# A change to a kernel

A Trainium2 kernel in raw Bass. Each change is traced through the code before it is run; then its result is given, and at the end why.

## The inputs

From the reference program:

~~~python
kernel_name = 'mk_gnn_preln_d2_gnn_r8_7c23f2'
~~~

The reference program's inputs, by name, type and shape:

~~~text
x: float32 [1250, 512]
src: int32 [20000]
dst: int32 [20000]
edge_attr_64: float32 [20000, 64]
L0_gnn_eps: float32 []
L0_gnn_W1: float32 [512, 1024]
L0_gnn_b1: float32 [1024]
L0_gnn_g1: float32 [1024]
L0_gnn_be1: float32 [1024]
L0_gnn_W2: float32 [1024, 512]
L0_gnn_b2: float32 [512]
L0_gnn_g2: float32 [512]
L0_gnn_be2: float32 [512]
L1_gnn_W1: float32 [1088, 512]
L1_gnn_b1: float32 [512]
L1_gnn_W2: float32 [512, 512]
L1_gnn_b2: float32 [512]
L1_gnn_W3: float32 [1024, 512]
L1_gnn_b3: float32 [512]
L1_gnn_W4: float32 [512, 512]
L1_gnn_b4: float32 [512]
L1_gnn_gamma: float32 [512]
L1_gnn_beta: float32 [512]
~~~

## The kernel

This version passes the check below. Parts that the changes do not touch are left out, as marked.

~~~python
from contextlib import ExitStack
import concourse.bass as bass
from concourse import mybir
ALU = mybir.AluOpType
ACT = mybir.ActivationFunctionType
F32 = mybir.dt.float32
F32R = mybir.dt.float32r
F16 = mybir.dt.float16
I16 = mybir.dt.int16
I32 = mybir.dt.int32
AX = mybir.AxisListType
P = 128
NODES, DIM, HID0, EDGE_DIM = 1250, 512, 1024, 64
EDGES = 20000
NT = -(-NODES // P)
NP = NT * P
KD = DIM // P
KH = HID0 // P
# ... lines 19 to 27 left out
KEYS = NT * DW
# ... lines 29 to 31 left out
SLOT = 3
# ... lines 33 to 37 left out
BLOCKS = 4
BW = NP // BLOCKS
LN_EPS = BN_EPS = 1e-5
Z_MAX = 20.0
SQ_SCALE = 2.0 ** 33
SQ_BACK = 2.0 ** -66
# ... lines 44 to 49 stand in the diff
def gnn_kernel(nc, x, src_cols, dst_cols, dst_rows, edge_attr_t, eps, cols, rows, w01, w02,
               w1, w2, w3, w4, out):
    ctx = ExitStack()
    with ctx:
        place = [nc.sbuf_base + (-nc.sbuf_base) % 64]
        def sb(name, shape, dt=F32, at=None):
            size = 2 if dt in (F16, I16) else 4
            for n in shape[1:]:
                size *= n
            if at is None:
                at = place[0]
                place[0] += size + (-size) % 32
            return nc.alloc_sbuf_tensor_at(name, shape, dt, offset=at), at + size + (-size) % 32
        X, _ = sb("x_nodes", [P, NT, DIM])
        h_at = place[0]
        H, agg_at = sb("h_nodes", [P, NT, DIM])
        AGG, _ = sb("agg_nodes", [P, NT, DIM])
        t1_at = place[0]
        T1, _ = sb("act_t", [P, KD, NP])
        h1t_at = place[0]
        H1T, _ = sb("hidden_t", [P, KH, NP])
        wa_at = place[0]
        WA, wb_at = sb("weights_a", [P, 2 * KD, DIM])
# ... lines 73 to 75 left out
        W2_HI, _ = sb("w2_hi", [P, KD, DIM], F32R)
        W2_LO, _ = sb("w2_lo", [P, KD, DIM], F32R)
        WE_HI, _ = sb("we_hi", [P, DIM], F32R)
        WE_LO, w2_end = sb("we_lo", [P, DIM], F32R)
        b2_at = place[0]
        B2_R, _ = sb("b2_parts", [P, DIM], F32R)
        ONES_R, _ = sb("ones", [P, P], F32R)
        rows_at = place[0]
        ROWS, _ = sb("rows", [P, 5, DIM])
        IDENT, _ = sb("ident", [P, P])
        SRC, _ = sb("src", [P, TILES], I32)
        DST, _ = sb("dst", [P, TILES], I32)
        REL_G, _ = sb("dst_in_group", [P, TILES])
        FROM_LOW, _ = sb("from_low", [P, GROUPS])
        BELOW_LOW, _ = sb("below_low", [P, GROUPS])
        RANGE, _ = sb("tile_range", [1, R_WORDS * GROUPS], I32)
        MIN_ROW, _ = sb("lowest_row", [1, HALVES * GROUPS], I32)
        ANY, _ = sb("any_more", [1, HALVES + 1], I32)
# ... lines 94 to 100 stand in the diff
        NBIAS, _ = sb("ln_bias", [P, NT])
        RSTD, _ = sb("rstd", [P, NT])
        TMP, _ = sb("tmp", [P, 5, NT])
        SCALE, _ = sb("bn_scale", [P, KH])
        SHIFT, _ = sb("bn_shift", [P, KH])
        EPS1, _ = sb("eps1", [P, 1])
        CONST, _ = sb("consts", [P, 2])
        PLACE, _ = sb("partition", [P, 1])
        iota_at = place[0]
        IOTA, _ = sb("iota", [P, NP])
        W4, at = sb("w4", [P, KD, DIM], at=iota_at)
        XWORK_0, at = sb("mish3_work_0", [P, 2, BW], at=at)
        XWORK_1, _ = sb("mish3_work_1", [P, 2, BW], at=b2_at)
        XWORK = (XWORK_0[:, :, :], XWORK_1[:, :, :])
        assert max(place[0], at) <= nc.sbuf_usable_end
        DST_G, at = sb("dst_groups", [GROUPS, GROUP * P], I32, at=t1_at)
        RNG_G, at = sb("range_groups", [GROUPS, R_WORDS], I32, at=at)
        LOHI, at = sb("lowest_highest", [GROUPS, 2], I32, at=at)
        LOW2, at = sb("lowest_of_half", [GROUPS, HALVES], at=at)
        SPREAD, at = sb("lowest_on_diagonal", [GROUPS, GROUPS, HALVES], at=at)
        HIGH2, at = sb("highest_of_half", [GROUPS, HALVES], I32, at=at)
        MULTI, at = sb("past_window", [GROUPS, 1], I32, at=at)
        SPAN, at = sb("span", [GROUPS, HALVES], at=at)
        PASSED, at = sb("stretches_passed", [GROUPS, HALVES, MORE_MAX], at=at)
        NEG_DW, at = sb("minus_stretches", [P, MORE_MAX + 1], at=at)
        RANGES_I, at = sb("ranges_int", [P, GROUPS, R_WORDS], I32, at=at)
        RANGES, at = sb("ranges", [P, GROUPS, R_WORDS], at=at)
        WINDOW, at = sb("in_window", [P, GROUPS], at=at)
        DSTF, at = sb("dst_f", [P, TILES], at=at)
        NEXT_G, at = sb("in_next_g", [P, TILES], at=at)
        SRC_I, at = sb("src_parts_int", [P, 2, TILES], I32, at=at)
        SRC_F, at = sb("src_parts", [P, 2, TILES], at=at)
        KEY, at = sb("key", [P, TILES], at=at)
        NEG_KEY, at = sb("minus_key", [P, TILES], at=at)
        NEG_LO, at = sb("minus_src_low", [P, TILES], at=at)
        WIDE_KEY, at = sb("wide_key", [P, TILES], at=at)
        REL_MIN, at = sb("dst_from_lowest", [P, TILES], at=at)
        assert at <= h1t_at
        LO_F, HI_F = SRC_F[:, 0, :], SRC_F[:, 1, :]
        COUNTS, at = sb("edge_counts", [P, NT, AW], I16, at=h1t_at)
        A_LO, at = sb("counts_lo", [P, 2, NP], F32R, at=at)
        assert at <= h1t_at + 4 * KH * NP
        KHOT, at = sb("key_onehot", [P, SLOT, MADE, KEYS], F16, at=wa_at)
        SHOT, at = sb("src_onehot", [P, SLOT, MADE, P], F16, at=at)
        ABS_D, at = sb("distances", [P, 2, KEYS + P], F16, at=at)
        HOTS_A, at = sb("both_onehots", [P, SLOT, KEYS + P], F16, at=at)
        XKHOT, at = sb("key_onehot_extra", [P, 2, KEYS], F16, at=at)
        XSHOT, at = sb("src_onehot_extra", [P, 2, P], F16, at=at)
        IOTA_H, at = sb("iota_half", [P, KEYS], F16, at=at)
        IOTA_K, at = sb("iota_wide_key", [P, NT, DW], at=at)
        assert at <= w2_end
        A_HI, at = sb("counts_hi", [P, 2, NP], F32R, at=wb_at)
        DIAG, at = sb("counts_diagonal", [P, 2, P], at=at)
        assert at <= w2_at
        H0_HI, _ = sb("h0_hi", [P, NT, DIM], F32R, at=agg_at)
        H0_LO, _ = sb("h0_lo", [P, NT, DIM], F32R, at=h_at)
        W2_RAW, WE_RAW = AGG[:, 0:KD, :], AGG[:, KD, :]
        W01_LO, _ = sb("w01_lo", [P, KD, HID0], F32R, at=wa_at)
        W01_HI, at = sb("w01_hi", [P, KD, HID0], F32R, at=w2_at)
        assert at <= w2_end
        W02_LO, _ = sb("w02_lo", [P, KH, DIM], F32R, at=wb_at)
        W02_HI, at = sb("w02_hi", [P, KH, DIM], F32R, at=agg_at)
        assert at <= t1_at
        Z0_HI, _ = sb("z0_t_hi", [P, KD, NP], F32R, at=t1_at)
# ... lines 165 to 168 left out
        H1_LO, _ = sb("hidden_lo", [P, KH, NP], F32R, at=h1t_at)
# ... lines 170 to 173 left out
        HT_HI, _ = sb("h_t_hi", [P, KD, NP], F32R, at=t1_at)
        HT_LO, _ = sb("h_t_lo", [P, KD, NP], F32R, at=h1t_at + 4 * KD * NP)
        W1_LO, _ = sb("w1_lo", [P, 2 * KD, DIM], F32R, at=wa_at)
        W1_HI, _ = sb("w1_hi", [P, 2 * KD, DIM], F32R, at=wb_at)
        PST, _ = sb("p_stage", [P, NT, DIM], at=h1t_at)
        EA, at = sb("mish1_work", [P, KD, PW], at=t1_at)
        EB, at = sb("mish2_work", [P, 2, DIM], at=at)
        HF, at = sb("h_full", [P, KD, PW], at=at)
        MSG, at = sb("message", [P, 2, DIM], at=at)
        MSG_HI, at = sb("message_hi", [P, 2, DIM], F32R, at=at)
        assert at <= h1t_at
        GP, at = sb("gather_pq", [P, 2 * SLOTS, DIM], at=h1t_at)
        AT_RAW, at = sb("edge_attr", [P, 2, PW], at=at)
        AT_R, at = sb("edge_attr_parts", [P, 2, PW], F32R, at=at)
        assert at <= h1t_at + 4 * KD * NP
        H_HI, at = sb("h_hi", [P, 2, KD, PW], F32R, at=h1t_at + 4 * KD * NP)
        H_LO, at = sb("h_lo", [P, 2, KD, PW], F32R, at=at)
        MSG_LO, at = sb("message_lo", [P, 2, DIM], F32R, at=at)
        assert at <= h1t_at + 4 * KH * NP
        HN_HI, _ = sb("hn_t_hi", [P, KD, NP], F32R, at=t1_at)
        HN_LO, _ = sb("hn_t_lo", [P, KD, NP], F32R, at=h1t_at)
        AG_HI, _ = sb("agg_t_hi", [P, KD, NP], F32R, at=h1t_at + 4 * KD * NP)
        AG_LO, at = sb("agg_t_lo", [P, KD, NP], F32R, at=w2_at)
        assert at <= w2_end
        W3_HI, _ = sb("w3_hi", [P, 2 * KD, DIM], F32R, at=wa_at)
        W3_LO, _ = sb("w3_lo", [P, 2 * KD, DIM], F32R, at=wb_at)
        UT, _ = sb("u_t", [P, KD, NP], at=agg_at)
        BANKS = ctx.enter_context(nc.psum_tensor("banks", [P, 8, 512], F32))
        Z1, SEG, Z2 = BANKS[:, 0:2, :], BANKS[:, 2:4, :], BANKS[:, 4:8, :]
        TR = BANKS[:, 0:4, :]
# ... lines 204 to 216 left out
        pool_const, dve_const, dve_chain = (sem(n) for n in ("pool_const", "dve_const", "dve_chain"))
        var_ready, std_ready, h_ready = (sem(n) for n in ("var_ready", "std_ready", "h_ready"))
# ... lines 219 to 224 left out
        norm_done, scale_ready, drow_in, r2_moved, rows_in = (sem(n) for n in
            ("norm_done", "scale_ready", "drow_in", "r2_moved", "rows_in"))
        gat1 = [sem(f"gathered1_{j}") for j in range(SLOTS)]
        hot_ready, seg_done, agg_done = sem("hot_ready"), sem("seg_done"), sem("agg_done")
        xhot_ready, xseg_done, xagg_done = sem("xhot_ready"), sem("xseg_done"), sem("xagg_done")
        tr_done = sem("tr_done")
        w3_hi, w3_lo, ag_hi, ag_lo, hn_hi, hn_lo = (sem(n) for n in
            ("w3_hi_made", "w3_lo_made", "ag_hi_made", "ag_lo_made", "hn_hi_made", "hn_lo_made"))
        mm_done, mm_moved = sem("mm_done"), sem("mm_moved")
        bn_ready, bn_applied = sem("bn_ready"), sem("bn_applied")
        w01_hi, w01_lo, w02_hi, w02_lo, w1_hi, w1_lo = (sem(n) for n in
            ("w01_hi_made", "w01_lo_made", "w02_hi_made", "w02_lo_made", "w1_hi_made", "w1_lo_made"))
        z0_hi, z0_lo, h1_hi, h1_lo, ht_hi, ht_lo = (sem(n) for n in
            ("z0_hi_made", "z0_lo_made", "h1_hi_made", "h1_lo_made", "ht_hi_made", "ht_lo_made"))
        q_moved, p_stored, q_stored = sem("q_moved"), sem("p_stored"), sem("q_stored")
# ... lines 240 to 252 left out
        def range_words(row, word, n):
            return RANGE[0:1, bass.ds(R_WORDS * row + word, n)]
        def live(s):
# ... lines 256 to 266 stand in the diff
        LOW_BANK = XBANK + 1
        Z0_PARTS = [((0, 3, 0, 0, 512), (0, 4, 0, 512, 512), (0, 5, 0, 1024, 256),
                     (1, 5, 256, 1024, 256), (1, 6, 0, 0, 512), (1, 7, 0, 512, 512)),
# ... lines 270 to 273 left out
        MM_1 = 0
        FREE = 4
        MM_2 = BLOCKS * KH
        MM_PQ = MM_2 + BLOCKS * KD
        TABLE_STORED = 16 * NT
        @block.sync
        def _(sp):
            sp.dma_start(DST_G[:, :], dst_rows.rearrange("(g t) e -> g (t e)", t=GROUP)).then_inc(drow_in, 16)
            sp.dma_start(SRC[:, :], src_cols).then_inc(idx_in, 16)
# ... lines 283 to 305 left out
            for nt in range(NT):
                sp.wait_ge(mm_moved, FREE + MM_PQ + nt + 1)
                sp.dma_start(p_tab[nt * P:(nt + 1) * P, :], PST[:, nt, :]).then_inc(p_stored, 16)
            sp.wait_ge(p_stored, TABLE_STORED)
            for j in range(2):
                sp.dma_start(AT_RAW[:, j, :], edge_attr_t[j, :, :]).then_inc(attr_in[j], 16)
            for nt in range(NT):
                sp.wait_ge(q_moved, nt + 1)
                sp.dma_start(q_tab[nt * P:(nt + 1) * P, :], AGG[:, nt, :]).then_inc(q_stored, 16)
            def attributes(i, pairs=2):
                for j in range(pairs):
                    sp.wait_ge(attr_ready, 2 * i + j - 1)
                    sp.dma_start(AT_RAW[:, j, :], edge_attr_t[bass.ds(2 * i + j, 1), :, :]
                                 .rearrange("o p e -> (o p) e")).then_inc(attr_in[j], 16)
            with sp.Fori(1, 1 + 2 * KD) as i:
                attributes(i)
                sp.dma_start(WB[:, bass.ds(i - 1, 1), :].rearrange("p o n -> p (o n)"),
                             w3[bass.ds((i - 1) * P, P), :]).then_inc(w3_in, 16)
# ... lines 324 to 330 stand in the diff
                sp.wait_ge(out_ready, nt + 1)
                sp.dma_start(out[nt * P:nt * P + n, :], H[0:n, nt, :]).then_inc(out_stored, 16)
            sp.wait_ge(out_stored, 16 * NT)
        @block.gpsimd
        def _(pool):
            nc.gpsimd.iota(NEG_DW[:, :], [[-DW, MORE_MAX + 1]], base=0, channel_multiplier=0,
                           allow_small_or_imprecise_dtypes=True).then_inc(pool_const, 1)
            nc.gpsimd.iota(IOTA[:, :], [[1, NP]], base=0, channel_multiplier=0,
# ... lines 339 to 341 left out
            nc.gpsimd.iota(IOTA_K[:, :, :], [[2048, NT], [1, DW]], base=0, channel_multiplier=0,
                           allow_small_or_imprecise_dtypes=True).then_inc(pool_const, 1)
            nc.gpsimd.memset(IDENT[:, :], 0.0).then_inc(pool_const, 1)
            pool.wait_ge(pool_const, 5)
            nc.gpsimd.affine_select(out=IDENT[:, :], in_=IDENT[:, :], compare_op=ALU.not_equal, fill=1.0,
                                    base=0, pattern=[[-1, P]], channel_multiplier=1).then_inc(pool_const, 1)
            nc.gpsimd.iota(PLACE[:, :], [[0, 1]], base=0, channel_multiplier=1,
                           allow_small_or_imprecise_dtypes=True).then_inc(pool_const, 1)
            def src_hots(n):
                if n >= SLOT:
                    pool.wait_ge(counted, n - SLOT + 1)
                for j in range(MADE):
                    t = GROUP * n + j
                    ins = nc.gpsimd.tensor_scalar(SHOT[:, n % SLOT, j, :], IOTA[:, 0:P], LO_F[:, t:t + 1], None, ALU.is_equal)
                ins.then_inc(src_hot, 1)
# ... lines 357 to 361 left out
            for done, part in enumerate((H0_HI, H0_LO)):
                for nt in range(NT):
                    if done:
                        pool.wait_ge(x_added, 16 * NT)
                    nc.gpsimd.dma_start(X[:, nt, :], part[:, nt, :].bitcast(F32), accum_op=ALU.add).then_inc(x_added, 16)
            pool.wait_ge(x_added, 32 * NT)
            pool.wait_ge(w02_in, 16 * KD)
# ... lines 369 to 376 stand in the diff
                if s >= SLOTS:
                    pool.wait_ge(z1_done, s - SLOTS + 1)
                for k in range(2):
# ... lines 380 to 382 left out
            def gather_q(s):
                j = s % SLOTS
                pool.wait_ge(gat1[j], 64 * (s // SLOTS) + 32)
                for k in range(2):
                    nc.gpsimd.indirect_dma_start(
                        GP[:, 2 * j + k, :], None, q_tab[:, :],
                        bass.IndirectOffsetOnAxis(ap=DST[:, 2 * s + k:2 * s + k + 1], axis=0),
                        compute_op=ALU.add).then_inc(gat1[j], 16)
# ... lines 391 to 407 left out
        def _(pe):
# ... lines 409 to 417 left out
            def segment_sum(bank, hots, rows):
                for j, (hot, row) in enumerate(zip(hots, rows)):
                    mm = pe.matmul(bank, hot, row, start=(j == 0), stop=(j == len(hots) - 1))
# ... lines 421 to 429 left out
            def count_edges(bank, sources, keys):
                for j, (source, key) in enumerate(zip(sources, keys)):
                    mm = pe.matmul(BANKS[:, bank, 0:KEYS], source, key, start=(j == 0), stop=(j == len(keys) - 1))
# ... lines 433 to 461 left out
            def z0_terms(w, c, part, a, h, first, last):
                f, bank, col, node, n = part
                return pe.matmul(BANKS[:, bank, col:col + n], h[:, c, f * P:(f + 1) * P], a[:, node:node + n],
                                 start=(first and c == 0 and col == 0), stop=(last and c == NT - 1), skip_group_check=True)
            pe.wait_ge(h0_lo, NT)
            for w, parts in enumerate(Z0_PARTS):
                for c in range(NT):
# ... lines 469 to 471 left out
                    for part in parts:
                        if w == 1 and c == 0 and part[1] in (3, 4):
                            pe.wait_ge(z0_lo, part[1] - 2)
                        z0_terms(w, c, part, high, H0_HI, True, False)
                        z0_terms(w, c, part, high, H0_LO, False, False)
                    pe.wait_ge(a_lo, m + 1)
                    for part in parts:
# ... lines 479 to 496 stand in the diff
                    for n, (w, a) in enumerate(((0, 1), (1, 0), (0, 0))):
                        mm = pe.matmul(bank, weights[w][:, k, o * P:(o + 1) * P], acts[a](k)[:, nodes],
                                       start=(k == 0 and n == 0), stop=(k == kn - 1 and n == 2), skip_group_check=True)
                    return mm
                for k in range(kn):
                    pe.wait_ge(ready, count(k))
                    for b in range(BLOCKS):
                        if k == 0:
                            pe.wait_ge(mm_moved, base + b + 1)
                        mm = terms(k, 0, b)
# ... lines 507 to 537 stand in the diff
                pe.wait_ge(gat1[slot], gathered)
                for b in range(2):
                    if after(s, 1):
                        pe.wait_ge(h_full[b], s)
                    for c in (2 * b, 2 * b + 1):
                        for k in range(2):
                            pe.matmul(Z1v[:, c, k * P:(k + 1) * P], GP[:, 2 * slot + k, c * P:(c + 1) * P],
                                      IDENT[:, :], is_transpose=True, skip_group_check=True,
                                      start=(c == 2 * b and k == 0), stop=False)
                    pe.wait_ge(attr_ready, s + 1)
                    for c in (2 * b, 2 * b + 1):
                        for w in (WE_HI, WE_LO):
                            mm = pe.matmul(Z1v[:, c, :], w[:, c * P:(c + 1) * P], AT_R[:, j, :],
                                           skip_group_check=True, start=False, stop=(w is WE_LO and c == 2 * b + 1))
                mm.then_inc(z1_done, 1)
            def z2(s, j, k):
# ... lines 554 to 564 left out
                for c in range(KD):
                    mm = pe.matmul(at, H_LO[:, j, c, e], W2_HI[:, c, :], start=False, stop=(c == KD - 1))
# ... lines 567 to 569 left out
            def segment1(s, j, last):
                pe.wait_ge(msg_lo, s + 1)
                for n, row in enumerate(MSG_ROWS):
                    mm = pe.matmul(SEG[:, 0, :], ONEHOT[:, j, n // 2, :], row, start=(j == 0 and n == 0), stop=(last and n == 3))
# ... lines 574 to 592 left out
            with pe.Fori(1, EDGE_PAIRS // SLOTS) as i:
                for j in range(SLOTS):
                    edge_step(SLOTS * i + j, j, 64 * (i + 1), 2 * i + (j - 4) // 2)
            for s in range(EDGE_PAIRS - EDGE_PAIRS % SLOTS, EDGE_PAIRS + 4):
# ... lines 597 to 604 stand in the diff
            with pe.Fori(0, BLOCKS) as b:
                for o in range(KD):
                    pe.wait_ge(u_ready, UPAIRS * b + o // 2 + 1)
                    for k in range(2 * KD):
                        high, low = (HN_HI, HN_LO) if k < KD else (AG_HI, AG_LO)
                        for n, (w, a) in enumerate(((W3_HI, low), (W3_LO, high), (W3_HI, high))):
                            mm = pe.matmul(Z2[:, o, 0:BW], w[:, k, o * P:(o + 1) * P], a[:, k % KD, bass.ds(b * BW, BW)],
                                           start=(k == 0 and n == 0), stop=(k == 2 * KD - 1 and n == 2))
                    mm.then_inc(mm_done, 1)
            pe.wait_ge(w4_in, 16)
            for nt in range(NT):
                pe.wait_ge(u_ready, UPAIRS + UPAIRS * (((nt + 1) * P - 1) // BW + 1))
                if nt >= 2:
                    pe.wait_ge(y_moved, nt - 1)
                for k in range(KD):
                    mm = pe.matmul(SEG[:, nt % 2, :], UT[:, k, nt * P:(nt + 1) * P], W4[:, k, :],
                                   start=(k == 0), stop=(k == KD - 1))
                mm.then_inc(y_done, 1)
        @block.scalar
        def _(act):
            def normalise(target, source, func, base, done):
                for g, (a, b) in enumerate(LN_GROUPS):
                    act.wait_ge(var_ready, base + g + 1)
                    nc.scalar.activation(TMP[:, 4, a:b], LN_MV[:, a:b, 1], ACT.Sqrt, bias=CONST[:, 1:2]).then_inc(std_ready, 1)
                    act.wait_ge(scale_ready, ln_groups[0] + 1)
                    ln_groups[0] += 1
                    for nt in range(a, b):
# ... lines 632 to 643 stand in the diff
                def apply(o):
                    act.wait_ge(bn_ready, var - VAR_BN1 + o + 1)
                    nc.scalar.activation(target[:, o, :], target[:, o, :], ACT.Relu, bias=SHIFT[:, o:o + 1],
                                         scale=SCALE[:, o:o + 1]).then_inc(bn_applied, 1)
                for o in range(on):
                    for b in range(BLOCKS):
                        act.wait_ge(mm_done, base + BLOCKS * o + b + 1)
                        nc.scalar.activation(target[:, o, b * BW:(b + 1) * BW], Z2[:, b, 0:BW], ACT.Identity,
# ... lines 652 to 658 stand in the diff
            act.wait_ge(pool_const, 2)
            some = IOTA[:, 0:AW // 2].rearrange("p (o w) -> p o w", o=1).broadcast_to([P, 2, AW // 2])
            for c in range(0, NT, 2):
                nc.scalar.mul(COUNTS[:, c:c + 2, :].bitcast(F32), some, 0.0).then_inc(counts_zero, 1)
            act.wait_ge(dve_const, 1)
            def distances(n):
# ... lines 665 to 667 left out
                nc.scalar.activation(ABS_D[:, n % 2, 0:KEYS], IOTA_H[:, :], ACT.Abs, bias=NEG_KEY[:, t:t + 1]).then_inc(distance_made, 1)
                nc.scalar.activation(ABS_D[:, n % 2, KEYS:], IOTA_H[:, 0:P], ACT.Abs, bias=NEG_LO[:, t:t + 1]).then_inc(distance_made, 1)
            def hots(n):
# ... lines 671 to 673 left out
                nc.scalar.activation(HOTS_A[:, n % SLOT, :], ABS_D[:, n % 2, :], ACT.Relu, bias=1.0, scale=-1.0).then_inc(hot_act, 1)
# ... lines 675 to 678 left out
            def normalise_0(target, nt, done):
                nc.scalar.activation(target[:, nt, :], X[:, nt, :], ACT.Relu, bias=NBIAS[:, nt:nt + 1],
                                     scale=RSTD[:, nt:nt + 1]).then_inc(done, 1)
# ... lines 682 to 712 left out
            def move_z0(w, n):
                f, bank, col, node, size = Z0_PARTS[w][n]
                act.wait_ge(z0_part, NT * (w + 1))
                nc.scalar.copy(Z0_HI[:, f, node:node + size], BANKS[:, bank, col:col + size]).then_inc(z0_hi, 1)
# ... lines 717 to 723 left out
            for m in range(NT + 2, 2 * NT):
                counts_high(m)
                if m < NT + 2 + KD:
                    c = m - NT - 2
                    act.wait_ge(w01_in, 16 * KD)
# ... lines 729 to 735 stand in the diff
                act.wait_ge(bn_applied, k + 1)
# ... lines 737 to 753 stand in the diff
                if after(s, 1):
                    act.wait_ge(h_full[1], s)
                nc.scalar.activation(EA[:, :, :], Z1v[:, :, :], ACT.Exp).then_inc(a_exp, 1)
            def sq1(s):
                act.wait_ge(a_exp, s + 1)
                nc.scalar.activation(EA[:, :, :], EA[:, :, :], ACT.Square, bias=SQ_SCALE, scale=SQ_SCALE).then_inc(a_sq, 1)
            def log1(s):
                act.wait_ge(a_sq, s + 1)
                nc.scalar.activation(EA[:, :, :], EA[:, :, :], ACT.Ln, bias=1.0, scale=SQ_BACK).then_inc(a_ln, 1)
            def inv1(s):
                act.wait_ge(a_ln, s + 1)
                nc.scalar.activation(EA[:, :, :], EA[:, :, :], ACT.Exp, scale=-1.0).then_inc(a_r, 1)
# ... lines 766 to 803 left out
                edge_step(s, s, 32)
            with act.Fori(1, LAST - 1) as i:
                for j in range(2):
# ... lines 807 to 814 stand in the diff
                    for o in (2 * q, 2 * q + 1):
                        act.wait_ge(mm_done, MM_PQ + 2 * NT + KD * b + o + 1)
                        nc.scalar.activation(UT[:, o, bass.ds(b * BW, BW)], Z2[:, o, 0:BW], ACT.Identity,
                                             bias=COLS[:, CB3 + o:CB3 + o + 1]).then_inc(u_bias, 1)
# ... lines 819 to 821 left out
                    nc.scalar.activation(work, work, ACT.Square, bias=1.0).then_inc(u_sq, 1)
                    act.wait_ge(u_sq, n + 1)
                    nc.scalar.activation(work, work, ACT.Ln, bias=1.0).then_inc(u_ln, 1)
                    act.wait_ge(u_ln, n + 1)
                    nc.scalar.activation(work, work, ACT.Exp, scale=-1.0).then_inc(u_r, 1)
            normalise(H, H, ACT.Identity, VAR_LN3, norm_done)
        @block.vector
        def _(dve):
            chain = [0]
            def link(ins):
                chain[0] += 1
                ins.then_inc(dve_chain, 1)
                dve.wait_ge(dve_chain, chain[0])
            extras = dve.alloc_register("dve_extras")
            dve.reg_mov(extras, 1)
# ... lines 837 to 862 stand in the diff
                    dve.wait_ge(std_ready, var + o + 1)
                    link(nc.vector.reciprocal(TMP[:, 0, c], TMP[:, 3, c]))
                    link(nc.vector.tensor_tensor(SCALE[:, c], TMP[:, 0, c], COLS[:, gamma + o:gamma + o + 1], ALU.mult))
                    link(nc.vector.tensor_tensor(TMP[:, 1, c], MV[:, o, 0:1], SCALE[:, c], ALU.mult))
                    nc.vector.tensor_tensor(SHIFT[:, c], COLS[:, beta + o:beta + o + 1], TMP[:, 1, c], ALU.subtract).then_inc(bn_ready, 1)
            def move_lo(target, high, base, high_made, done, scale=1.0):
                for nt in range(NT):
                    dve.wait_ge(high_made, nt + 1)
                    at = slice(nt * P, (nt + 1) * P)
                    nc.vector.scalar_tensor_tensor(target[:, :, at], TR[:, (base + nt) % 4, :].rearrange("p (c e) -> p c e", c=KD),
                                                   scale, high[:, :, at].bitcast(F32), ALU.mult, ALU.subtract).then_inc(done, 1)
# ... lines 874 to 880 left out
            def make_hots(hots, rel, tile, past=0):
                for j, at in enumerate(hots):
                    ins = nc.vector.tensor_scalar(at, IOTA[:, bass.ds(past * P, P)], rel[:, bass.ds(tile + j, 1)], None, ALU.is_equal)
# ... lines 884 to 886 left out
            def add_sums(n, row, bank):
                next_tile = dve.snap(range_regs[n][R_NEXT], min_val=0, max_val=NT - 1)
                for nt, where in ((low_tile(n), FROM_LOW), (next_tile, BELOW_LOW)):
                    at = node_tile(nt)
                    ins = nc.vector.scalar_tensor_tensor(at, bank, where[:, bass.ds(row, 1)], at, ALU.mult, ALU.add)
# ... lines 892 to 1097 left out
            for done, n in enumerate(Z0_MOVES[0][:2]):
                move_z0(0, n, done + 1)
            counts_step(NT + 1)
            for done, n in enumerate(Z0_MOVES[0][2:]):
                move_z0(0, n, done + 3)
            for m in range(NT + 2, 2 * NT):
                counts_step(m)
                if m < NT + 2 + KD:
                    c = m - NT - 2
                    dve.wait_ge(w01_hi, c + 1)
                    nc.vector.tensor_tensor(W01_LO[:, c, :], WA0[:, c, :], W01_HI[:, c, :].bitcast(F32), ALU.subtract).then_inc(w01_lo, 1)
            dve.wait_ge(x_added, 32 * NT)
            for done, n in enumerate(Z0_MOVES[1]):
                move_z0(1, n, done + 7)
            batch_norm(H1T, KH, CG1, CBE1, MM_1, VAR_BN1)
# ... lines 1113 to 1129 stand in the diff
            nc.vector.tensor_copy(W2_HI[:, :, :], W2_RAW).then_inc(dve_chain, 1)
            nc.vector.tensor_copy(WE_HI[:, :], WE_RAW).then_inc(dve_chain, 1)
            nc.vector.tensor_copy(B2_R[0:1, :], ROWS[0:1, ROW_B2, :]).then_inc(dve_chain, 1)
            nc.vector.tensor_copy(B2_R[32:33, :], ROWS[32:33, ROW_B2, :]).then_inc(dve_chain, 1)
            chain[0] += 4
            dve.wait_ge(dve_chain, chain[0])
            nc.vector.tensor_tensor(W2_LO[:, :, :], W2_RAW, W2_HI[:, :, :].bitcast(F32), ALU.subtract).then_inc(dve_chain, 1)
            nc.vector.tensor_tensor(WE_LO[:, :], WE_RAW, WE_HI[:, :].bitcast(F32), ALU.subtract).then_inc(dve_chain, 1)
            nc.vector.tensor_tensor(B2_R[32:33, :], ROWS[32:33, ROW_B2, :], B2_R[32:33, :].bitcast(F32), ALU.subtract).then_inc(dve_chain, 1)
            chain[0] += 3
            dve.wait_ge(dve_chain, chain[0])
            def wide(row):
                return ROWS[:, row:row + 1, :].broadcast_to([P, NT, DIM])
            dve.wait_ge(h_ready, 2 * NT)
            link(nc.vector.tensor_tensor(X[:, :, :], X[:, :, :], wide(ROW_BETA), ALU.add))
# ... lines 1145 to 1218 left out
            nc.vector.memset(AGG[:, :, :], 0.0).then_inc(agg_done, 1)
            for s in range(4):
                edge_step(s, s % 2, s // 2)
            with dve.Fori(2, LAST - 1) as i:
                for j in range(2):
                    edge_step(2 * i + j, j, i)
# ... lines 1225 to 1232 stand in the diff
                    n, work = UPAIRS * b + q, XWORK[q]
                    at = UT[:, 2 * q:2 * q + 2, bass.ds(b * BW, BW)]
                    dve.wait_ge(u_bias, 2 * n + 2)
# ... lines 1236 to 1238 left out
                    nc.vector.scalar_tensor_tensor(at, work, -0.5, at, ALU.add, ALU.mult).then_inc(u_ready, 1)
            def finish(g):
                a, b = LN_GROUPS[g]
                for nt in range(a, b):
                    dve.wait_ge(norm_done, nt + 1)
                    link(nc.vector.tensor_tensor(H[:, nt, :], H[:, nt, :], ROWS[:, ROW_GAMMA, :], ALU.mult))
                    nc.vector.tensor_tensor(H[:, nt, :], H[:, nt, :], X[:, nt, :], ALU.add).then_inc(out_ready, 1)
            for g, (a, b) in enumerate(LN_GROUPS):
# ... lines 1247 to 1294 left out
~~~

## The check

Each version is built for the chip and then run in the instruction-level simulator with its race detector on. The run must end, and the outputs must be finite and agree with the reference within bounds. A version can fail by a data race, a semaphore race, a deadlock, NaN or inf, wrong values, a read of memory that it has not written, or a refusal by the build. The simulator fills memory that was never written with NaN and refuses most reads of bytes that still belong to an earlier tile.

## Change 1, to the kernel above

~~~diff
--- before.py
+++ after.py
@@ -44,6 +44,8 @@
 BN_PIECES = [(b * BW, min((b + 1) * BW, NODES)) for b in range(BLOCKS)]
 LN_GROUPS = [(a, min(a + 3, NT)) for a in range(0, NT, 3)]
 LG = len(LN_GROUPS)
+FILLS = [(a, min(a + 4, NT)) for a in range(0, NT, 4)]
+FN = len(FILLS)
 CB1, CG1, CBE1, CB2, CG2, CBE2, CB3 = 0, 8, 16, 24, 28, 32, 36
 NCOLS = 40
 ROW_B1, ROW_B2, ROW_B4, ROW_GAMMA, ROW_BETA = range(5)
@@ -94,7 +96,7 @@
         ONEHOT, _ = sb("onehot", [P, 2, 2, P], F32R)
         XHOT_R, _ = sb("onehot_extra_r", [P, 2, P], F32R)
         COLS, _ = sb("cols", [P, NCOLS])
-        STATS, _ = sb("stats", [P, NT, 6])
+        STATS, _ = sb("stats", [P, NT, 12])
         BSTATS, _ = sb("bn_stats", [P, KH, 6 * BLOCKS])
         MV, _ = sb("bn_mean_var", [P, KH, 2])
         LN_MV, _ = sb("ln_mean_var", [P, NT, 2])
@@ -256,11 +258,13 @@
             return not isinstance(s, int) or 0 <= s < EDGE_PAIRS
         def after(s, first):
             return not isinstance(s, int) or s >= first
-        TR_R2 = 0
+        TR_HT = FN * KD
+        TR_AG = TR_HT + NT
+        TR_HN = TR_AG + NT
         VAR_BN1 = LG
         VAR_BN2 = VAR_BN1 + KH
         VAR_LN2 = VAR_BN2 + KD
-        VAR_LN3 = VAR_LN2 + LG
+        VAR_LN3 = VAR_LN2 + FN
         SUMS1 = 1
         EDGE_GROUPS = -(-EDGE_PAIRS // 2)
         XBANK = 2 * SLOT
@@ -324,7 +328,7 @@
             with sp.Fori(1 + 2 * KD, EDGE_PAIRS // 2) as i:
                 attributes(i)
             attributes(EDGE_PAIRS // 2, EDGE_PAIRS % 2)
-            sp.wait_ge(tr_done, 2 * NT + 1)
+            sp.wait_ge(tr_done, TR_AG + 1)
             sp.dma_start(W4[:, :, :], w4.rearrange("(k p) n -> p k n", p=P)).then_inc(w4_in, 16)
             for nt in range(NT):
                 n = min(P, NODES - nt * P)
@@ -369,8 +373,10 @@
             nc.gpsimd.tensor_copy(W02_HI[:, :, :], WB[:, :, :]).then_inc(w02_hi, 1)
             pool.wait_ge(w02_hi, 1)
             nc.gpsimd.tensor_tensor(W02_LO[:, :, :], WB[:, :, :], W02_HI[:, :, :].bitcast(F32), ALU.subtract).then_inc(w02_lo, 1)
-            pool.wait_ge(w1_hi, 1)
-            nc.gpsimd.tensor_tensor(W1_LO[:, :, :], WA[:, :, :], W1_HI[:, :, :].bitcast(F32), ALU.subtract).then_inc(w1_lo, 1)
+            pool.wait_ge(bn_ready, KH + KD)
+            for k in range(2 * KD):
+                pool.wait_ge(w1_hi, k + 1)
+                nc.gpsimd.tensor_tensor(W1_LO[:, k, :], WA[:, k, :], W1_HI[:, k, :].bitcast(F32), ALU.subtract).then_inc(w1_lo, 1)
             pool.wait_ge(idx_in, 32)
             def gather_p(s):
                 j = s % SLOTS
@@ -479,18 +485,21 @@
                         mm = z0_terms(w, c, part, low, H0_HI, False, True)
                     mm.then_inc(z0_part, 1)
             freed = []
-            def transposes(source, ready, count, moved, base, back=False):
-                for nt in range(NT):
-                    n = len(freed)
-                    pe.wait_ge(ready, count(nt))
-                    if n >= 4:
-                        pe.wait_ge(*freed[n - 4])
-                    for c in range(KD):
-                        view = source[:, c, nt * P:(nt + 1) * P] if back else source[:, nt, c * P:(c + 1) * P]
-                        mm = pe.transpose(TR[:, n % 4, c * P:(c + 1) * P], view, IDENT[:, :])
-                    mm.then_inc(tr_done, 1)
-                    freed.append((moved, base + nt + 1))
-            def product_t(base, weights, acts, kn, on, ready, count):
+            def fill(views, moved):
+                n = len(freed)
+                if n >= 4:
+                    pe.wait_ge(*freed[n - 4])
+                for i, view in enumerate(views):
+                    mm = pe.transpose(TR[:, n % 4, i * P:(i + 1) * P], view, IDENT[:, :])
+                mm.then_inc(tr_done, 1)
+                freed.append(moved)
+            def transpose_node(source, nt, moved):
+                fill([source[:, nt, c * P:(c + 1) * P] for c in range(KD)], (moved, nt + 1))
+            def transpose_back(c):
+                for q, (a, b) in enumerate(FILLS):
+                    pe.wait_ge(bn_applied, KH + c + 1 + ((b * P - 1) // BW if c == KD - 1 else 0))
+                    fill([T1[:, c, nt * P:(nt + 1) * P] for nt in range(a, b)], (r2_moved, FN * c + q + 1))
+            def product_t(base, weights, acts, kn, on, ready, count, between=None):
                 def terms(k, o, b):
                     bank = Z2[:, bass.ds(b, 1), 0:BW].rearrange("p o n -> p (o n)")
                     nodes = bass.ds(b * BW, BW)
@@ -507,31 +516,44 @@
                         if k == kn - 1:
                             mm.then_inc(mm_done, 1)
                 for o in range(1, on):
-                    with pe.Fori(0, BLOCKS) as b:
-                        pe.wait_ge(mm_moved, base + BLOCKS * o + b + 1)
-                        for k in range(kn):
-                            mm = terms(k, o, b)
-                        mm.then_inc(mm_done, 1)
+                    for first, end in ((0, BLOCKS // 2), (BLOCKS // 2, BLOCKS)):
+                        with pe.Fori(first, end) as b:
+                            pe.wait_ge(mm_moved, base + BLOCKS * o + b + 1)
+                            for k in range(kn):
+                                mm = terms(k, o, b)
+                            mm.then_inc(mm_done, 1)
+                        if between and first == 0:
+                            between(o - 1)
             pe.wait_ge(pool_const, 7)
             pe.wait_ge(w01_lo, KD)
             product_t(MM_1, (W01_HI, W01_LO), (lambda k: Z0_HI[:, k, :], z0_low), KD, KH,
                       z0_lo, lambda k: Z0_READY[k])
             pe.wait_ge(w02_lo, 1)
             product_t(MM_2, (W02_HI, W02_LO), (hidden_hi, lambda k: H1_LO[:, k, :]), KH, KD,
-                      h1_lo, lambda k: k + 1)
-            transposes(T1, bn_applied, lambda nt: KH + KD, r2_moved, 0, back=True)
-            transposes(H, h_ready, lambda nt: NT + nt + 1, ht_lo, 0)
-            pe.wait_ge(w1_lo, 1)
-            for part, moved, base in ((0, mm_moved, FREE + MM_PQ), (1, q_moved, 0)):
-                for nt in range(NT):
-                    pe.wait_ge(ht_lo, nt + 1)
-                    if nt >= 2:
-                        pe.wait_ge(moved, base + nt - 1)
-                    for k in range(KD):
-                        for a, w in ((HT_LO, W1_HI), (HT_HI, W1_LO), (HT_HI, W1_HI)):
-                            mm = pe.matmul(Z2[:, 2 * part + nt % 2, :], a[:, k, nt * P:(nt + 1) * P], w[:, KD * part + k, :],
-                                           start=(k == 0 and a is HT_LO), stop=(k == KD - 1 and a is HT_HI and w is W1_HI))
-                    mm.then_inc(mm_done, 1)
+                      h1_lo, lambda k: k + 1, between=transpose_back)
+            transpose_back(KD - 1)
+            def ht(nt):
+                pe.wait_ge(h_ready, NT + nt + 1)
+                transpose_node(H, nt, ht_lo)
+            def pq(part, nt, moved, base):
+                pe.wait_ge(ht_lo, nt + 1)
+                if nt >= 2:
+                    pe.wait_ge(moved, base + nt - 1)
+                for k in range(KD):
+                    for a, w in ((HT_LO, W1_HI), (HT_HI, W1_LO), (HT_HI, W1_HI)):
+                        mm = pe.matmul(Z2[:, 2 * part + nt % 2, :], a[:, k, nt * P:(nt + 1) * P], w[:, KD * part + k, :],
+                                       start=(k == 0 and a is HT_LO), stop=(k == KD - 1 and a is HT_HI and w is W1_HI))
+                mm.then_inc(mm_done, 1)
+            ht(0)
+            ht(1)
+            pe.wait_ge(w1_lo, KD)
+            for nt in range(NT):
+                pq(0, nt, mm_moved, FREE + MM_PQ)
+                if nt + 2 < NT:
+                    ht(nt + 2)
+            pe.wait_ge(w1_lo, 2 * KD)
+            for nt in range(NT):
+                pq(1, nt, q_moved, 0)
             pe.wait_ge(mm_moved, FREE + MM_PQ + NT)
             pe.wait_ge(q_moved, NT)
             def z1(s, slot, j, gathered):
@@ -597,8 +619,11 @@
                 edge_step(s, s % SLOTS, 64 * (s // SLOTS + 1), (s - 4) // 2)
             extra_sums = pe.snap(extras)
             pe.wait_ge(xagg_done, extra_sums)
-            transposes(AGG, agg_done, lambda nt: SUMS1 + EDGE_GROUPS, ag_lo, 0)
-            transposes(H, h_ready, lambda nt: 2 * NT, hn_lo, 0)
+            pe.wait_ge(agg_done, SUMS1 + EDGE_GROUPS)
+            for nt in range(NT):
+                transpose_node(AGG, nt, ag_lo)
+            for nt in range(NT):
+                transpose_node(H, nt, hn_lo)
             pe.wait_ge(w3_lo, KD)
             pe.wait_ge(ag_lo, NT)
             pe.wait_ge(hn_lo, NT)
@@ -632,12 +657,14 @@
                         nc.scalar.activation(target[:, nt, :], source[:, nt, :], func, bias=NBIAS[:, nt:nt + 1],
                                              scale=RSTD[:, nt:nt + 1]).then_inc(done, 1)
             ln_groups = [0]
+            def move_hi_node(target, nt, base, done, scale=1.0):
+                act.wait_ge(tr_done, base + nt + 1)
+                nc.scalar.mul(target[:, :, nt * P:(nt + 1) * P],
+                              TR[:, (base + nt) % 4, :].rearrange("p (c e) -> p c e", c=KD), scale).then_inc(done, 1)
             def move_hi(target, base, done, scale=1.0):
                 for nt in range(NT):
-                    act.wait_ge(tr_done, base + nt + 1)
-                    nc.scalar.mul(target[:, :, nt * P:(nt + 1) * P],
-                                  TR[:, (base + nt) % 4, :].rearrange("p (c e) -> p c e", c=KD), scale).then_inc(done, 1)
-            def move_product(base, target, on, bias, var):
+                    move_hi_node(target, nt, base, done, scale)
+            def move_product(base, target, on, bias, var, apply_at):
                 def std(o):
                     act.wait_ge(var_ready, var + o + 1)
                     nc.scalar.activation(TMP[:, 3, o:o + 1], MV[:, o, 1:2], ACT.Sqrt, bias=CONST[:, 1:2]).then_inc(std_ready, 1)
@@ -652,7 +679,7 @@
                                              bias=COLS[:, bias + o:bias + o + 1]).then_inc(mm_moved, 1)
                         if o > 0 and b == 0:
                             std(o - 1)
-                        if o > 0 and b == 1:
+                        if o > 0 and b == apply_at:
                             apply(o - 1)
                 return lambda: std(on - 1), lambda: apply(on - 1)
             nc.scalar.preload_act_table_set("sqrt_and_others")
@@ -729,7 +756,7 @@
                     nc.scalar.copy(W01_HI[:, c, :], WA0[:, c, :]).then_inc(w01_hi, 1)
             for n in Z0_MOVES[1]:
                 move_z0(1, n)
-            last_std, last_apply = move_product(MM_1, H1T, KH, CB1, VAR_BN1)
+            last_std, last_apply = move_product(MM_1, H1T, KH, CB1, VAR_BN1, 1)
             last_std()
             act.wait_ge(mm_done, MM_2)
             for k in range(KH):
@@ -737,17 +764,48 @@
                 nc.scalar.copy(hidden_hi(k), H1T[:, k, :]).then_inc(h1_hi, 1)
                 if k == 0:
                     last_apply()
-            last_std, last_apply = move_product(MM_2, T1, KD, CB2, VAR_BN2)
-            last_std()
-            last_apply()
+            def w1_high(k):
+                nc.scalar.copy(W1_HI[:, k, :], WA[:, k, :]).then_inc(w1_hi, 1)
+            last_std, _ = move_product(MM_2, T1, KD, CB2, VAR_BN2, 0)
             act.wait_ge(w1_in, 16)
             act.wait_ge(mm_done, MM_PQ)
-            nc.scalar.copy(W1_HI[:, :, :], WA[:, :, :]).then_inc(w1_hi, 1)
-            normalise(H, X, ACT.Relu, VAR_LN2, h_ready)
-            move_hi(HT_HI, NT, ht_hi)
-            for nt in range(NT):
+            w1_high(0)
+            w1_high(1)
+            last_std()
+            w1_high(2)
+            w1_high(3)
+            act.wait_ge(bn_ready, KH + KD)
+            for b in range(BLOCKS):
+                at = T1[:, KD - 1, b * BW:(b + 1) * BW]
+                nc.scalar.activation(at, at, ACT.Relu, bias=SHIFT[:, KD - 1:KD], scale=SCALE[:, KD - 1:KD]).then_inc(bn_applied, 1)
+            def std_2(g):
+                a, b = FILLS[g]
+                act.wait_ge(var_ready, VAR_LN2 + g + 1)
+                nc.scalar.activation(TMP[:, 4, a:b], LN_MV[:, a:b, 1], ACT.Sqrt, bias=CONST[:, 1:2]).then_inc(std_ready, 1)
+            def normalise_2(nt):
+                if nt % 4 == 0:
+                    act.wait_ge(scale_ready, LG + nt // 4 + 1)
+                nc.scalar.activation(H[:, nt, :], X[:, nt, :], ACT.Relu, bias=NBIAS[:, nt:nt + 1],
+                                     scale=RSTD[:, nt:nt + 1]).then_inc(h_ready, 1)
+            def p_out(nt):
                 act.wait_ge(mm_done, MM_PQ + nt + 1)
                 nc.scalar.copy(PST[:, nt, :], Z2[:, nt % 2, :]).then_inc(mm_moved, 1)
+            std_2(0)
+            normalise_2(0)
+            normalise_2(1)
+            std_2(1)
+            for nt in range(NT):
+                move_hi_node(HT_HI, nt, TR_HT, ht_hi)
+                if nt + 2 < NT:
+                    if nt == 2:
+                        std_2(2)
+                    normalise_2(nt + 2)
+                if nt < KD:
+                    w1_high(KD + nt)
+                if nt > 0:
+                    p_out(nt - 1)
+            p_out(NT - 1)
+            ln_groups[0] += FN
             nc.scalar.preload_act_table_set("natural_log_exp_and_others")
             def exp1(s):
                 act.wait_ge(z1_done, s + 1)
@@ -807,8 +865,8 @@
                     edge_step(2 * i + j, j, 16 * (i + 2))
             for s in range(2 * (LAST - 1), EDGE_PAIRS + 2):
                 edge_step(s, s % 2, 16 * (s // 2 + 2))
-            move_hi(AG_HI, 2 * NT, ag_hi, scale=-2.0)
-            move_hi(HN_HI, 3 * NT, hn_hi)
+            move_hi(AG_HI, TR_AG, ag_hi, scale=-2.0)
+            move_hi(HN_HI, TR_HN, hn_hi)
             with act.Fori(0, BLOCKS) as b:
                 for q in range(UPAIRS):
                     n, work = UPAIRS * b + q, XWORK[q]
@@ -837,26 +895,28 @@
             def ln_stats(source, g):
                 a, b = LN_GROUPS[g]
                 for nt in range(a, b):
-                    nc.vector.bn_stats(STATS[:, nt, :], source[:, nt, :]).then_inc(dve_chain, 1)
+                    nc.vector.bn_stats(STATS[:, nt, 0:6], source[:, nt, :]).then_inc(dve_chain, 1)
                 chain[0] += b - a
                 for nt in range(a, b):
                     dve.wait_ge(dve_chain, chain[0] - (b - 1 - nt))
-                    ins = nc.vector.bn_aggr(LN_MV[:, nt, :], STATS[:, nt, :])
+                    ins = nc.vector.bn_aggr(LN_MV[:, nt, :], STATS[:, nt, 0:6])
                     if nt == b - 1:
                         ins.then_inc(var_ready, 1)
-            def ln_scale(g, count):
-                a, b = LN_GROUPS[g]
+            def ln_scale(g, count, groups=LN_GROUPS):
+                a, b = groups[g]
                 dve.wait_ge(std_ready, count + g + 1)
                 link(nc.vector.reciprocal(RSTD[:, a:b], TMP[:, 4, a:b]))
                 nc.vector.scalar_tensor_tensor(NBIAS[:, a:b], LN_MV[:, a:b, 0], -1.0, RSTD[:, a:b],
                                                ALU.mult, ALU.mult).then_inc(scale_ready, 1)
-            def batch_norm(source, on, gamma, beta, base, var):
+            def batch_norm(source, on, gamma, beta, base, var, between=None):
                 for o in range(on):
                     c = slice(o, o + 1)
                     for b, (first, end) in enumerate(BN_PIECES):
                         dve.wait_ge(mm_moved, FREE + base + BLOCKS * o + b + 1)
                         nc.vector.bn_stats(BSTATS[:, o, 6 * b:6 * b + 6], source[:, o, first:end]).then_inc(dve_chain, 1)
                         chain[0] += 1
+                        if between and b == 1 and o > 0:
+                            between(o - 1)
                     dve.wait_ge(dve_chain, chain[0])
                     nc.vector.bn_aggr(MV[:, o, :], BSTATS[:, o, :]).then_inc(var_ready, 1)
                     dve.wait_ge(var_ready, var + o + 1)
@@ -1113,17 +1173,37 @@
             for k in range(KH):
                 dve.wait_ge(h1_hi, k + 1)
                 nc.vector.tensor_tensor(H1_LO[:, k, :], H1T[:, k, :], hidden_hi(k).bitcast(F32), ALU.subtract).then_inc(h1_lo, 1)
-            batch_norm(T1, KD, CG2, CBE2, MM_2, VAR_BN2)
-            for g, (a, b) in enumerate(LN_GROUPS):
+            FIRST = (KD - 1) * P
+            def residual(c, q):
+                a, b = FILLS[q]
+                f = FN * c + q
+                dve.wait_ge(tr_done, f + 1)
+                at = X[:, a:b, c * P:(c + 1) * P]
+                nc.vector.tensor_tensor(at, at, TR[:, f % 4, 0:(b - a) * P].rearrange("p (t e) -> p t e", e=P), ALU.add).then_inc(r2_moved, 1)
+            def residual_early(c):
+                for q in range(FN):
+                    residual(c, q)
+                if c == KD - 2:
+                    dve.wait_ge(r2_moved, FN * (KD - 1))
+                    for nt in range(NT):
+                        nc.vector.bn_stats(STATS[:, nt, 0:6], X[:, nt, 0:FIRST]).then_inc(dve_chain, 1)
+                    chain[0] += NT
+            batch_norm(T1, KD, CG2, CBE2, MM_2, VAR_BN2, between=residual_early)
+            for q, (a, b) in enumerate(FILLS):
+                residual(KD - 1, q)
+                if q > 0:
+                    ln_scale(q - 1, VAR_LN2, FILLS)
+                dve.wait_ge(r2_moved, FN * (KD - 1) + q + 1)
                 for nt in range(a, b):
-                    dve.wait_ge(tr_done, TR_R2 + nt + 1)
-                    nc.vector.tensor_tensor(X[:, nt, :], X[:, nt, :], TR[:, (TR_R2 + nt) % 4, :], ALU.add).then_inc(r2_moved, 1)
-                dve.wait_ge(r2_moved, b)
-                ln_stats(X, g)
-                if g > 0:
-                    ln_scale(g - 1, VAR_LN2)
-            ln_scale(LG - 1, VAR_LN2)
-            move_lo(HT_LO, HT_HI, NT, ht_hi, ht_lo)
+                    nc.vector.bn_stats(STATS[:, nt, 6:12], X[:, nt, FIRST:]).then_inc(dve_chain, 1)
+                chain[0] += b - a
+                for nt in range(a, b):
+                    dve.wait_ge(dve_chain, chain[0] - (b - 1 - nt))
+                    ins = nc.vector.bn_aggr(LN_MV[:, nt, :], STATS[:, nt, :])
+                    if nt == b - 1:
+                        ins.then_inc(var_ready, 1)
+            ln_scale(FN - 1, VAR_LN2, FILLS)
+            move_lo(HT_LO, HT_HI, TR_HT, ht_hi, ht_lo)
             dve.wait_ge(split_in, 48)
             dve.wait_ge(rows_in, 16)
             link(nc.vector.tensor_scalar(W2_RAW, W2_RAW, -2.0, None, ALU.mult))
@@ -1225,8 +1305,8 @@
             for s in range(2 * (LAST - 1), EDGE_PAIRS + 3):
                 edge_step(s, s % 2, s // 2)
             dve.wait_ge(agg_done, SUMS1 + EDGE_GROUPS)
-            move_lo(AG_LO, AG_HI, 2 * NT, ag_hi, ag_lo, scale=-2.0)
-            move_lo(HN_LO, HN_HI, 3 * NT, hn_hi, hn_lo)
+            move_lo(AG_LO, AG_HI, TR_AG, ag_hi, ag_lo, scale=-2.0)
+            move_lo(HN_LO, HN_HI, TR_HN, hn_hi, hn_lo)
             link(nc.vector.tensor_tensor(H[:, :, :], H[:, :, :], wide(ROW_B4), ALU.add))
             with dve.Fori(0, BLOCKS) as b:
                 for q in range(UPAIRS):
~~~

### Trace

1. The hunks in order.
 - FILLS is (0,4),(4,8),(8,10), so FN=3.
 - STATS grows from [P,10,6] to [P,10,12].
 - TR_HT=12, TR_AG=22, TR_HN=32; VAR_LN2=16, VAR_LN3=19.
 - SP waits `tr_done` 23 before loading W4.
 - Pool splits W1_LO by k, after `bn_ready` 12.
 - PE gets `fill`, `transpose_node` and `transpose_back`. `product_t` gets `between`. The P product is interleaved with the H transposes. The AG/HN transposes are rewritten.
 - ACT gets `move_hi_node` and `apply_at`, W1_HI by k, the last BN column in four pieces, and `std_2`, `normalise_2`, `p_out` in a new order.
 - AG/HN moves use the new bases.
 - DVE: `ln_stats` uses STATS 0:6, `ln_scale` takes groups, `batch_norm` takes `between`, the residual goes by column, and LN2 statistics come in two pieces.

2. Space. STATS goes from 240 bytes (padded to 256) to 480, so 224 bytes more. Several allocation lines are left out, so the total cannot be formed; growth is small.

3. MM_2 with transposes between, first trip. Does `transpose_back(0)` wait on something behind it?
 - PE at o=1 does blocks 0 and 1, then waits `bn_applied` KH+0+1 = 9.
 - ACT with `apply_at` 0 moves (o=1,b=0), runs std(0), then apply(0), which waits `bn_ready` 9.
 - DVE gives that at the end of its o=0 trip, which needs only moves of o=0.
 - DVE at o=1 calls `residual_early(0)` after b=1. It needs the move of (1,1), whose matmuls PE issued before the transposes.
 It closes. The trips o=2 (column 1) and o=3 (column 2) have the same shape.

4. Banks of the fills. Fill n goes to bank n%4 and waits `freed[n-4]`. Fill 4 waits `r2_moved` 1, fill 8 waits 5, fill 11 waits 8. DVE increments `r2_moved` once per residual in the order f=0..11, reading bank f%4. Z2 is banks 4 to 7, so the product in flight does not share a bank. The view `"p (t e) -> p t e"` puts node a+i at i*P, where `fill` wrote it. The indices agree.

5. Last column. The wait is KH+4 plus (b*P-1)//BW. For b=4, 511//320=1 gives 13, two pieces, 640 nodes, covering 512. For b=8, 1023//320=3 gives 15, all pieces. ACT's pieces wait `bn_ready` 12. This closes.

6. Statistics. `residual_early(2)` waits `r2_moved` 9, then ten `bn_stats` over X columns 0:384 fill STATS 0:6, each counted in `chain`. The later ones fill 6:12 from columns 384:512 after `r2_moved` 10, 11, 12. `bn_aggr` joins counts 384 and 128; BN_PIECES already joins 320s with a 290. X's accumulating DMAs are finished at `dve.wait_ge(x_added, 32 * NT)`. Sound.

7. W1 parts. ACT writes W1_HI (the bytes of W02_LO) only after `mm_done` MM_PQ = 32+16 = 48, so MM_2 has read W02_LO. Pool overwrites WA[:,k] only after `w1_hi` k+1, hence after ACT's read of it. ACT has made k=0..3 before the LN2 section, so `w1_lo` can reach 4 and PE passes `pe.wait_ge(w1_lo, KD)`.

8. HT_HI lies on T1. ACT's first write waits `tr_done` 13, behind all twelve reads of T1, and matmuls complete in program order by the Trainium skill's TensorE page. No overlap.

9. LN2 order between ACT and DVE, with `std_ready` at 16 after BN2 (4+8+4).
 - DVE q=0: residual, `bn_aggr`, `var_ready` 17.
 - ACT `std_2(0)` gives `std_ready` 17.
 - DVE q=1: `ln_scale(0)` passes and gives `scale_ready` 5; then `var_ready` 18.
 - ACT `normalise_2(0)` and `(1)` run; `std_2(1)` gives `std_ready` 18.
 - DVE q=2: `ln_scale(1)` passes, `scale_ready` 6, `var_ready` 19.
 - DVE then reaches `ln_scale(FN - 1, VAR_LN2, FILLS)`, whose `dve.wait_ge(std_ready, count + g + 1)` needs 16+2+1 = 19.

10. Who gives `std_ready` 19, and what stands in front of it? Only `std_2(2)`, under `if nt == 2` in the ACT loop. By hand:
 - nt=0: `move_hi_node` 0 waits `tr_done` 13. PE gives it, as `ht(0)` needs `h_ready` 11 from `normalise_2(0)`, and fill 12 waits `r2_moved` 9. Then `normalise_2(2)`, `w1_high(4)`.
 - nt=1: `move_hi_node` 1 waits `tr_done` 14, given by `ht(1)`. `normalise_2(3)` needs nothing new, since nt%4 is 3. `w1_high(5)`. Then `if nt > 0: p_out(nt - 1)` is `p_out(0)`, with `act.wait_ge(mm_done, MM_PQ + nt + 1)` = 49.
 - nt=2, with `std_2(2)`, lies behind that wait.

11. Can `mm_done` reach 49 first? MM_1 and MM_2 give exactly 48. The 49th is `pq(0, 0)`, which starts with `pe.wait_ge(ht_lo, nt + 1)` = 1. `ht_lo` is incremented only by `move_lo(HT_LO, HT_HI, TR_HT, ht_hi, ht_lo)`, and on DVE that call stands after `ln_scale(FN - 1, ...)`. DVE stands at `std_ready` 19 while the semaphore is 18. The circle is ACT on `mm_done` 49, PE on `ht_lo` 1, DVE on `std_ready` 19, ACT. Each wait sits in its own engine's stream, so nothing goes around it. No timing changes it.

12. Could a surplus on `std_ready` break the circle? The other printed increments are one per BN column and one per LN group, matching VAR_BN1=LG and the later offsets. LN1's own ACT lines are left out, but a surplus there would also let BN waits pass early. The printed offsets leave 18.

13. Remaining places. AG fills are n=22..31 and the moves use (22+nt)%4; HN uses 32. The PE wait on `agg_done` stands before them. SP's 23 is the first AG transpose, as 21 was before. `ln_groups[0] += FN` matches three scale increments. The dropped `h_ready` 20 wait is covered by `ht(9)`. No second fault appears.

14. Weighing. Bank use, aliases and counts before LN2 hold. The circle of steps 9 to 11 is certain on every schedule and comes before any output is stored. The forecast is a hang with ACT at `p_out(0)`, PE at `pq(0, 0)` and DVE at the last `ln_scale` of LN2.

Verdict before the run: it deadlocks (chance of passing: 3 in 100).

### Result

The version deadlocked.

~~~text
DeadlockException: Deadlock detected!
simulate(): machine quiescent with 55 timeline(s) still parked — deadlock:
  core 0 I-195: parked on SemWait { wait: SyncWait { sync_type: semaphore, id: 167, ant_name: Some("mm_moved"), wait_mode: sem_ge_imm, wait_value: Some(53), wait_reg: None }, receive_overhead_ns: 0 }
  core 0 I-4218: parked on SemWait { wait: SyncWait { sync_type: semaphore, id: 181, ant_name: Some("ht_lo_made"), wait_mode: sem_ge_imm, wait_value: Some(1), wait_reg: None }, receive_overhead_ns: 29 }
  core 0 I-549: parked on SemWait { wait: SyncWait { sync_type: semaphore, id: 174, ant_name: Some("w1_hi_made"), wait_mode: sem_ge_imm, wait_value: Some(7), wait_reg: None }, receive_overhead_ns: 35 }
~~~

## Trying a fix

Steps 9 to 11 found it. Line I-4218, `ht_lo_made` at 1, is PE in `pq(0, 0)`; `mm_moved` 53 is SP behind `p_out(0)`; `w1_hi_made` 7 is Pool behind `w1_high(6)`. The printed excerpt shows neither ACT nor DVE. `std_2(2)` must precede `p_out(0)`.

~~~diff
--- before.py
+++ after.py
@@ -798,5 +798,5 @@
                 move_hi_node(HT_HI, nt, TR_HT, ht_hi)
                 if nt + 2 < NT:
-                    if nt == 2:
+                    if nt == 1:
                         std_2(2)
                     normalise_2(nt + 2)
~~~

At `nt` 1, `std_2(2)` needs `var_ready` 19, which DVE gives after `std_ready` 18 from `std_2(1)`. It then gives 19, so `move_lo` can start and `pq(0, 0)` follows, before `p_out(0)` needs it. Later waits close: `normalise_2(8)` finds `scale_ready` 7, and fill 16 waits only for `ht_lo` 1. No count or space changes. The remaining risk is a race that the hang hid, perhaps in left-out lines. Chance of passing: 85 in 100.

The patched version passed the check.

The run confirms that moving `std_2(2)` ahead of `p_out(0)` opens the circle; the patched version was not run on a chip. It cures the fault. It gives up a little freedom: `normalise_2(3)` and `w1_high(5)` now stand behind `var_ready` 19. The forecast's "fill 16 waits only for `ht_lo` 1" holds for the wait inside `fill` alone: `ht(4)` first waits for `h_ready` 15, from `normalise_2(4)`. No other printed place needs mending.

## Why change 1 failed

The rule comes from the code: in-order streams whose semaphore waits form a circle, here three of them, cannot go on, whatever the timing. Before the change, `normalise(H, X, ACT.Relu, VAR_LN2, h_ready)` issued the Sqrt of every LN2 group before the first copy of P, so DVE's last `ln_scale` never stood behind the P product. A chip would hang too (not run). The Trainium skill's page on debugging hangs names an unsatisfiable set of semaphore waits as a usual cause.

The trace in hindsight. The forecast was right, by the real cause; steps 9 to 11 decided it. Step 3 has one false clause: DVE's o=0 trip does not need only moves of o=0. It also waits for `std_ready` 13, which ACT's `std(0)` gives after the move of (1,0). PE issues the matmuls of (1,0) before the transposes, so the step's conclusion stands.

Step 12 rested partly on left-out LN1 lines. The deadlock settles that doubt, since a surplus on `std_ready` would have let DVE go on to raise `ht_lo`. The patched version passes with only the place of `std_2(2)` changed, so the bank, alias and statistics parts of steps 3 to 8 hide no fault that the check sees. It also bears out step 13, which named no second fault.

To carry over. When a change interleaves one engine's stages, as ACT's `std_2`, `normalise_2` and `p_out` here, list what each other engine must have received from that stream before each newly placed wait can be met. Check that every one of those increments is issued ahead of that wait in the stream, the last group's included.
